# A change to a kernel

A Trainium2 kernel in raw Bass. Each change is traced through the code before it is run; then its result is given, and at the end why.

## The inputs

From the reference program:

~~~python
kernel_name = 'mk_decoder_preln_d2_seqx_r4_5e934d'
~~~

The reference program's inputs, by name, type and shape:

~~~text
x: float32 [8, 512, 256]
ctx_1024: float32 [8, 512, 256]
fside_BxSxS2_0: float32 [8, 512, 512]
mask_BxSxS2_ik1: int32 [8, 512, 512]
L0_attn_Wq: float32 [256, 256]
L0_attn_bq: float32 [256]
L0_attn_Wk: float32 [256, 256]
L0_attn_bk: float32 [256]
L0_attn_Wv: float32 [256, 256]
L0_attn_bv: float32 [256]
L0_attn_Wo: float32 [256, 256]
L0_attn_bo: float32 [256]
L0_xattn_w_q: float32 [256, 256]
L0_xattn_w_kv: float32 [512, 256]
L0_xattn_w_out: float32 [256, 256]
L0_xattn_b_out: float32 [256]
L0_ffn_w_gate: int32 [768, 256]
L0_ffn_w_up: int32 [768, 256]
L0_ffn_w_down: int32 [256, 768]
L1_attn_q_w: float32 [256, 256]
L1_attn_q_b: float32 [256]
L1_attn_kv_w: float32 [256, 512]
L1_attn_kv_b: float32 [512]
L1_attn_o_w: float32 [256, 256]
L1_attn_o_b: float32 [256]
L1_xattn_wq_k: float32 [256, 256]
L1_xattn_wq_b: float32 [256]
L1_xattn_wk_k: float32 [256, 256]
L1_xattn_wk_b: float32 [256]
L1_xattn_wv_k: float32 [256, 256]
L1_xattn_wv_b: float32 [256]
L1_xattn_wo_k: float32 [256, 256]
L1_xattn_wo_b: float32 [256]
L1_ffn_w1: float32 [1024, 256]
L1_ffn_w2: float32 [256, 1024]
~~~

## The kernel

This version passes the check below. Parts that the changes do not touch are left out, as marked.

~~~python
from contextlib import ExitStack
import numpy as np
import concourse.bass as bass
from concourse import mybir
from concourse.alu_op_type import AluOpType as ALU
ACT = mybir.ActivationFunctionType
AX = mybir.AxisListType
F32 = mybir.dt.float32
BF16 = mybir.dt.bfloat16
I32 = mybir.dt.int32
P = 128
B, S, D, H = 8, 512, 256, 16
DH = D // H
T = S // P
F = D // P
G = H // 4
# ... lines 17 to 19 left out
NPART = 6 * DH
R_POS = NPART
R_MAX = NPART + 2
K_MAX, K_ALL = NPART + 2, NPART + 5
Q_PARTS = (0, 0, 1, 1, 0, 2)
K_PARTS = (0, 1, 0, 1, 2, 0)
ISCALE = 1.0 / DH ** 0.5
NEG_CAUSAL = -float(2.0 ** 100)
NEG_MASK = 999292928.0 / ISCALE
MAGIC = 12582912.0
NW = 3
class Phase:
    def __init__(self, name, n, src, dst, causal=False, rope=False, cross=False, weighted=False):
        self.name, self.n, self.src, self.dst = name, n, src, dst
        self.causal, self.rope, self.cross, self.weighted = causal, rope, cross, weighted
        self.w = n % 2
    def q0(self, kt):
        return P * kt if self.causal else 0
    def keys(self, qt):
        return P * (qt + 1) if self.causal else S
# ... lines 40 to 90 stand in the diff
    def __init__(self, steps):
        self.n = {}
        total = {}
        for t, step in enumerate(steps):
            for item in order_of(step):
                kind = item[0]
                keys = [kind] + ["ring"] * (kind in RING_ITEMS)
                self.n[(t, item)] = {key: total.get(key, 0) for key in keys}
                for key in keys:
                    total[key] = total.get(key, 0) + 1
        self.total = total
    def ring(self, t, item):
        return self.n[(t, item)]["ring"]
    def count(self, t, item):
# ... lines 105 to 110 stand in the diff
            "probs_made values_made acc_saved inv_made neg1_made neg2_made neg3_made neg_made max_rows_in y_out "
            "mask_in0 mask_in1 mask_made g_in0 g_in1 g_in2 g_in3 pool_weighed dve_weighed slope_in").split()
    def __init__(self, nc, ctx, dram, group):
        self.nc, self.dram, self.group = nc, dram, group
        def sb(name, shape, dt):
# ... lines 116 to 125 left out
        self.tri_kq = sb("tri_kq", [P, P], BF16)
        self.diag = sb("diag", [P, P], BF16)
        self.qs = sb("qs", [P, 2, H, S], BF16)
        self.ks = sb("ks", [P, 2, H, S], BF16)
        self.v = sb("v", [P, 2, T, H, 32], F32)
        self.probs = sb("probs", [P, 2, 4, S], F32)
        self.xin = sb("xin", [P, T, D], F32)
# ... lines 133 to 158 left out
            self.diag2 = sb("diag2", [P, P], BF16)
            self.gT = sb("gT", [P, T, S], F32)
            self.maskT = sb("maskT", [P, 2, T, S], BF16)
# ... lines 162 to 167 left out
        self.sem = {name: ctx.enter_context(nc.semaphore(f"{name}_{group}")) for name in self.SEMS}
        self.setup_sem = [ctx.enter_context(nc.semaphore(f"setup{i}_{group}")) for i in range(3)]
    def setup(self, phases):
        nc, d, s = self.nc, self.dram, self.setup_sem
        loads, made, _ = s
        with nc.Block() as block:
            @block.sync
            def _(sp):
                n = 0
                def load(dst, src):
                    nonlocal n
                    sp.dma_start(dst, src).then_inc(loads, 16)
# ... lines 180 to 189 left out
                load(self.tri_kq[:], d["mats"][2])
                load(self.diag[:], d["mats"][3])
                if self.group == 0:
                    load(self.cos[:], d["rope"][0])
                    load(self.sin[:], d["rope"][1])
                else:
                    load(self.diag2[:], d["mats"][4])
                for par in range(2):
                    load(self.ks[R_POS:K_ALL, par, :, :], d["key_rows"])
                    load(self.qs[R_POS:R_MAX, par, :, :], d["slopes"][0])
                sp.wait_ge(loads, n)
            @block.vector
            def _(dve):
                nc.vector.memset(self.mhalf[:], -0.5).then_inc(made, 1)
                if self.group == 1:
                    nc.vector.memset(self.ones_right[:, 0:16], 0.0).then_inc(made, 1)
# ... lines 206 to 214 stand in the diff
        with nc.Block() as block:
            @block.sync
            def _(sp):
                self.sync_program(sp, steps, pl)
            @block.gpsimd
            def _(pool):
                self.pool_program(pool, steps, pl)
            @block.scalar
            def _(act):
                self.act_program(act, steps, pl)
            @block.vector
            def _(dve):
                self.dve_program(dve, steps, pl)
            @block.tensor
            def _(pe):
                self.pe_program(pe, steps, pl)
        self.clear(self.sem.values())
    def fill_wait(self, pe, k):
        if k >= NW:
            pe.wait_ge(self.sem[f"free{k % NW}"], k // NW)
    def filled_wait(self, eng, k):
        eng.wait_ge(self.sem["filled"], k + 1)
    def freed(self, ins, k):
        ins.then_inc(self.sem[f"free{k % NW}"], 1)
    def taken_wait(self, eng, pl, t, item):
        if pl.has(t, item):
            k = pl.ring(t, item)
            eng.wait_ge(self.sem[f"free{k % NW}"], k // NW + 1)
    def pe_past(self, eng, pl, t, item):
        if pl.has(t, item):
            eng.wait_ge(self.sem["filled"], pl.ring(t, item) + 1)
    def sync_program(self, sp, steps, pl):
        d, s = self.dram, self.sem
        news = [t for t, st in enumerate(steps) if st.new]
# ... lines 249 to 251 left out
        for t, st in enumerate(steps):
            if st.new:
                ph, b, par = st.new
                n = news.index(t)
                if n:
                    sp.wait_ge(s["xn_made"], n)
                    sp.wait_ge(s["xres_made"], n)
                sp.dma_start(self.xin[:], d[ph.src][b].rearrange("(t p) f -> p t f", p=P)).then_inc(s["x_in"], 16)
                if ph.cross:
                    self.pe_past(sp, pl, t - 1, ("v", 1))
                    sp.dma_start(self.ctxT[:], d["ctxT"][b].rearrange("(f p) c -> p f c", p=P)).then_inc(s["ctx_in"], 16)
                if self.group == 1:
                    if self.units_before(steps, t):
                        sp.wait_ge(s["values_made"], self.units_before(steps, t))
                    sp.dma_start(self.qs[R_POS:R_MAX, par, :, :], d["slopes"][1 if ph.n == 2 else 0]).then_inc(s["slope_in"], 16)
            if st.unit and st.unit[0].weighted and not (t and steps[t - 1].unit[0].weighted):
                for kt in range(T):
                    sp.dma_start(self.gT[:, kt, :], d["gT"][st.unit[1], kt * P:(kt + 1) * P, :]).then_inc(s[f"g_in{kt}"], 16)
                    g_n[kt] += 1
            for item in order_of(st):
                kind = item[0]
                if kind == "out" and item[1] == 1:
                    ph, b, par = st.tail
                    self.taken_wait(sp, pl, t, ("out", 1))
                    sp.dma_start(d[ph.dst][b].rearrange("(t p) f -> p t f", p=P), self.y[:]).then_inc(s["y_out"], 16)
                    y_n += 1
# ... lines 278 to 288 stand in the diff
                        sp.wait_ge(s["values_made"], self.units_before(steps, t))
                    stack = self.qs if x == "q" else self.ks
                    for j, part in enumerate(Q_PARTS if x == "q" else K_PARTS):
                        sp.dma_start(stack[DH * j:DH * j + DH, par, :, :],
                                     scr[part].rearrange("(h i) c -> i h c", i=DH)).then_inc(s[f"stack_{x}_in"], 16)
                elif kind == "mask":
                    ph, b, par = st.new
# ... lines 296 to 300 left out
                    src = (d["maskT"] if i < 4 else d["mask"])[b, (i % 4) * P:(i % 4 + 1) * P, :]
                    sp.dma_start(self.mask_raw[:, masks % 2, :], src).then_inc(s[f"mask_in{masks % 2}"], 16)
                    masks += 1
                elif kind == "negT":
                    ph, b, par = st.unit if item[1] == "unit" else st.new
                    n = pl.count(t, item)
                    self.taken_wait(sp, pl, t, item)
# ... lines 308 to 313 left out
                elif kind == "values" and st.unit[0].weighted and item[1] >= 12 and t + 1 < len(steps) \
                        and steps[t + 1].unit and steps[t + 1].unit[0].weighted:
                    kt = item[1] - 12
                    U = pl.count(t, ("weigh", item[1]))
                    sp.wait_ge(s["pool_weighed"], U + 1)
                    sp.wait_ge(s["dve_weighed"], U + 1)
                    sp.dma_start(self.gT[:, kt, :], d["gT"][steps[t + 1].unit[1], kt * P:(kt + 1) * P, :]).then_inc(s[f"g_in{kt}"], 16)
                    g_n[kt] += 1
        tot = pl.total
        if news:
            sp.wait_ge(s["x_in"], 16 * len(news))
# ... lines 325 to 327 left out
            sp.wait_ge(s["stack_q_in"], 96 * len(news))
            sp.wait_ge(s["stack_k_in"], 96 * len(news))
            if self.group == 1:
                sp.wait_ge(s["slope_in"], 16 * len(news))
        if tot.get("negT"):
            sp.wait_ge(s["max_rows_in"], 48 * tot["negT"])
        if y_n:
            sp.wait_ge(s["y_out"], 16 * y_n)
    def pool_program(self, pool, steps, pl):
        nc, s = self.nc, self.sem
        news = [t for t, st in enumerate(steps) if st.new]
        for t, st in enumerate(steps):
            for item in order_of(st):
                kind = item[0]
                if kind == "stats":
                    n = news.index(t)
                    pool.wait_ge(s["stats_made"], 2 * n + 2)
                    nc.gpsimd.tensor_scalar(self.veps[:], self.mv[:, :, 1], EPS, None, ALU.add).then_inc(s["eps_added"], 1)
                    pool.wait_ge(s["eps_added"], n + 1)
                    nc.gpsimd.tensor_tensor(self.rstd[:], self.veps[:], self.mhalf[:], ALU.pow).then_inc(s["rstd_made"], 1)
                elif kind == "xT" and item[1] == 1:
                    ph, b, par = st.new
                    if self.units_before(steps, t):
                        pool.wait_ge(s["values_made"], self.units_before(steps, t))
                    nc.gpsimd.memset(self.v[:, par, :, :, 16:32], 0.0 if ph.weighted else 1.0).then_inc(s["v_init"], 1)
# ... lines 353 to 367 left out
                elif kind == "res":
                    ph, b, par = st.new
                    self.taken_wait(pool, pl, t, ("out", 1))
# ... lines 371 to 373 left out
                elif kind == "weigh":
                    u = item[1]
                    U = pl.count(t, item)
                    kt = u % T
                    pool.wait_ge(s["probs_made"], 2 * (self.units_before(steps, t) + u) + 1)
                    pool.wait_ge(s[f"g_in{kt}"], 16 * self.g_loads(steps, t))
                    if U:
                        pool.wait_ge(s["values_made"], self.units_before(steps, t) + u)
                    nc.gpsimd.tensor_tensor(self.wprobs[:, 0:2, :], self.probs[:, u % 2, 0:2, :],
                                            self.gT[:, kt:kt + 1, :].broadcast_to([P, 2, S]), ALU.mult).then_inc(s["pool_weighed"], 1)
    def units_before(self, steps, t):
        return 16 * sum(bool(q.unit) for q in steps[:t])
    def g_loads(self, steps, t):
        return sum(bool(q.unit and q.unit[0].weighted) for q in steps[:t + 1])
    def act_program(self, act, steps, pl):
        nc, s = self.nc, self.sem
        masks = 0
        for t, st in enumerate(steps):
            for item in order_of(st):
# ... lines 393 to 407 stand in the diff
                    g = item[1]
                    self.pe_past(act, pl, t, ("gather", g - 1, "unit") if g else ("gather", G - 1, "tail"))
                    nc.scalar.activation(self.o_sum[:], self.acc[:], ACT.Copy).then_inc(s["acc_saved"], 1)
                elif kind == "turn":
                    k = pl.ring(t, item)
                    self.filled_wait(act, k)
                    self.pe_past(act, pl, t - 1, ("out", 1))
                    self.freed(nc.scalar.activation(self.oT[:, item[1], :], self.w[k % NW][:], ACT.Copy), k)
                elif kind == "xT":
                    k = pl.ring(t, item)
                    self.filled_wait(act, k)
                    self.pe_past(act, pl, t - 1, ("v", 1))
                    self.freed(nc.scalar.activation(self.xnT[:, item[1], :], self.w[k % NW][:], ACT.Copy), k)
                elif kind in ("q", "k"):
                    ph, b, par = st.new
                    k = pl.ring(t, item)
                    self.filled_wait(act, k)
                    if pl.has(t - 1, ("cast2", kind)):
                        act.wait_ge(s["part_made"], 2 * pl.count(t - 1, ("cast2", kind)) + 2)
# ... lines 427 to 429 left out
                elif kind == "cast1":
# ... lines 431 to 437 left out
                    else:
                        self.taken_wait(act, pl, t, (x, 0))
                        self.taken_wait(act, pl, t, (x, 1))
# ... lines 441 to 445 left out
                elif kind == "mask":
# ... lines 447 to 450 left out
                    if i == 0 and self.units_before(steps, t):
                        act.wait_ge(s["values_made"], self.units_before(steps, t))
# ... lines 453 to 468 left out
    def dve_program(self, dve, steps, pl):
        nc, s = self.nc, self.sem
        news = [t for t, st in enumerate(steps) if st.new]
        for t, st in enumerate(steps):
            for item in order_of(st):
                kind = item[0]
                if kind == "stats":
                    n = news.index(t)
                    dve.wait_ge(s["x_in"], 16 * (n + 1))
                    for qt in range(T):
                        ins = nc.vector.bn_stats(self.bn[:, qt, :], self.xin[:, qt, :])
                    ins.then_inc(s["stats_made"], 1)
                    dve.wait_ge(s["stats_made"], 2 * n + 1)
                    for qt in range(T):
                        ins = nc.vector.bn_aggr(self.mv[:, qt, :], self.bn[:, qt, :])
                    ins.then_inc(s["stats_made"], 1)
                elif kind == "norm":
                    n = news.index(t)
                    dve.wait_ge(s["rstd_made"], n + 1)
# ... lines 488 to 493 left out
                    ins.then_inc(s["xn_made"], 1)
                elif kind == "rope":
                    n = pl.count(t, item)
                    x = self.f32[item[1]]
                    self.taken_wait(dve, pl, t, (item[1], 0))
                    self.taken_wait(dve, pl, t, (item[1], 1))
# ... lines 500 to 507 left out
                elif kind == "v":
# ... lines 509 to 511 left out
                    if self.units_before(steps, t) and item[1] == 0:
                        dve.wait_ge(s["values_made"], self.units_before(steps, t))
                    r = item[1]
                    self.freed(nc.vector.tensor_tensor(
                        self.v[:, par, 2 * r:2 * r + 2, :, 0:DH],
                        self.w[k % NW][:].rearrange("p (t h i) -> p t h i", t=2, i=DH),
                        self.bias_v[:, ph.w:ph.w + 1, :].rearrange("p a (h i) -> p a h i", i=DH).broadcast_to([P, 2, H, DH]),
                        ALU.add), k)
                elif kind == "max":
                    _, who, h, qt = item
                    ph, b, par = st.unit if who == "unit" else st.new
                    k = pl.ring(t, item)
                    bank = self.w[k % NW]
                    place = (h // 4) % 2
                    self.filled_wait(dve, k)
                    if ph.weighted:
                        if who == "new":
                            dve.wait_ge(s["mask_made"], 8 * self.masked(steps, t))
                        ins = nc.vector.tensor_tensor_reduce(bank[:], bank[:], self.mneg[:, par, qt, :], 1.0, -3.0e38,
                                                             ALU.add, ALU.max, self.mx[:, place, qt, h % 4:h % 4 + 1])
                    else:
                        ins = nc.vector.tensor_reduce(self.mx[:, place, qt, h % 4:h % 4 + 1], bank[:, 0:ph.keys(qt)],
                                                      AX.X, ALU.max)
                    self.freed(ins, k)
# ... lines 536 to 545 stand in the diff
                    nc.vector.tensor_scalar(self.mp[:, pc, :, 0, :], self.mx[:, pc], -1.0, None, ALU.mult).then_inc(s["neg1_made"], 1)
                    dve.wait_ge(s["neg1_made"], n + 1)
                    nc.vector.scalar_tensor_tensor(out=self.mr[:, pc], in0=self.mx[:, pc], scalar=-1.0, in1=self.mp[:, pc, :, 0, :],
                                                   op0=ALU.mult, op1=ALU.subtract).then_inc(s["neg2_made"], 1)
                    dve.wait_ge(s["neg2_made"], n + 1)
# ... lines 551 to 554 left out
                elif kind == "gather":
                    g = item[1]
                    k = pl.ring(t, item)
                    n = pl.count(t, item)
                    bank = self.w[k % NW][:].rearrange("p (t h i) -> p t h i", t=T, i=32)
                    self.filled_wait(dve, k)
                    if n:
                        pk = self.gather_rings(pl)[n - 1]
                        dve.wait_ge(s[f"free{pk % NW}"], pk // NW + 1)
# ... lines 564 to 567 left out
                    self.freed(nc.vector.tensor_tensor(
                        self.o_norm[:, :, 64 * g:64 * g + 64].rearrange("p t (h i) -> p t h i", i=DH),
                        bank[:, :, :, 0:DH], self.inv[:, :, :, None].broadcast_to([P, T, 4, DH]), ALU.mult), k)
                elif kind == "out":
                    ph, b, par = st.tail
# ... lines 573 to 580 stand in the diff
                elif kind == "weigh":
                    u = item[1]
                    U = pl.count(t, item)
                    kt = u % T
                    dve.wait_ge(s["probs_made"], 2 * (self.units_before(steps, t) + u) + 2)
                    dve.wait_ge(s[f"g_in{kt}"], 16 * self.g_loads(steps, t))
                    if U:
                        dve.wait_ge(s["values_made"], self.units_before(steps, t) + u)
                    nc.vector.tensor_tensor(self.wprobs[:, 2:4, :], self.probs[:, u % 2, 2:4, :],
                                            self.gT[:, kt:kt + 1, :].broadcast_to([P, 2, S]), ALU.mult).then_inc(s["dve_weighed"], 1)
    def gather_rings(self, pl):
        return sorted(pl.ring(t, it) for (t, it) in pl.n if it[0] == "gather")
    def masked(self, steps, t):
        return sum(bool(q.new and q.new[0].weighted) for q in steps[:t + 1])
    def pe_program(self, pe, steps, pl):
        nc, s = self.nc, self.sem
        news = [t for t, st in enumerate(steps) if st.new]
        mm = nc.tensor.matmul
        for t, st in enumerate(steps):
            for item in order_of(st):
                kind = item[0]
                if kind in RING_ITEMS:
                    k = pl.ring(t, item)
# ... lines 604 to 632 stand in the diff
                    U = pl.count(t, item)
                    g, kt = u // T, u % T
                    q0 = ph.q0(kt)
                    pe.wait_ge(s["probs_made"], 2 * U + 2)
                    if u == 0:
                        self.taken_wait(pe, pl, t - 1, ("v", 0))
                        self.taken_wait(pe, pl, t - 1, ("v", 1))
                        if t and steps[t - 1].new:
                            pe.wait_ge(s["v_init"], news.index(t - 1) + 1)
                    if kt == 0 and U >= 4:
                        pe.wait_ge(s["acc_saved"], U // T)
                    if ph.weighted:
                        n = pl.count(t, ("weigh", u))
                        pe.wait_ge(s["pool_weighed"], n + 1)
                        pe.wait_ge(s["dve_weighed"], n + 1)
                    for hh in range(4):
                        out = self.acc[32 * hh:32 * hh + 32, q0:S]
# ... lines 650 to 657 left out
                    ins.then_inc(s["values_made"], 1)
                elif kind == "gather":
                    g, who = item[1], item[2]
                    if who == "unit" or t:
                        at = (t, ("save", g)) if who == "unit" else (t - 1, ("save", g))
                        if pl.has(*at):
                            pe.wait_ge(s["acc_saved"], pl.count(*at) + 1)
# ... lines 665 to 667 left out
                    ins.then_inc(s["filled"], 1)
                elif kind == "turn":
                    if item[1] == 0:
                        self.taken_wait(pe, pl, t, ("gather", G - 1, "tail"))
# ... lines 672 to 675 left out
                    ins.then_inc(s["filled"], 1)
                elif kind == "out":
                    ph = st.tail[0]
                    if item[1] == 0:
                        self.taken_wait(pe, pl, t, ("turn", 0))
                        self.taken_wait(pe, pl, t, ("turn", 1))
# ... lines 682 to 687 left out
                    ins.then_inc(s["filled"], 1)
                elif kind == "xT":
                    pe.wait_ge(s["xn_made"], news.index(t) + 1)
# ... lines 691 to 694 left out
                    ins.then_inc(s["filled"], 1)
                elif kind in ("q", "k", "v"):
                    ph = st.new[0]
                    m = "qkv".index(kind)
                    src = self.ctxT if ph.cross and kind != "q" else self.xnT
                    if kind == "q" and item[1] == 0:
                        self.taken_wait(pe, pl, t, ("xT", 0))
                        self.taken_wait(pe, pl, t, ("xT", 1))
                    if kind == "k" and item[1] == 0 and ph.cross:
                        pe.wait_ge(s["ctx_in"], 16 * sum(steps[i].new[0].cross for i in news if i <= t))
                    self.fill_wait(pe, k)
                    if kind == "v":
                        for j in range(2):
                            kt = 2 * item[1] + j
# ... lines 709 to 716 left out
                    ins.then_inc(s["filled"], 1)
                elif kind == "max":
                    _, who, h, qt = item
# ... lines 720 to 732 left out
                    ins.then_inc(s["filled"], 1)
                elif kind == "negT":
                    pe.wait_ge(s["neg_made"], pl.count(t, ("neg",) + item[1:]) + 1)
                    self.fill_wait(pe, k)
                    half = bank[0:12, 0:S // 2].bitcast(BF16)
# ... lines 738 to 740 left out
                    ins.then_inc(s["filled"], 1)
    def run(self, phases):
# ... lines 743 to 745 left out
        def at(i):
            return (seq[i][0], seq[i][1], i % 2) if 0 <= i < len(seq) else None
        def pair(i):
            self.block([Step(at(i + e - 2), at(i + e - 1), at(i + e)) for e in range(2)])
        for n, ph in enumerate(phases):
# ... lines 751 to 755 left out
FFN_NW = 8
def ffn_order(front, main, main_items):
# ... lines 758 to 760 left out
        for i, item in enumerate(front):
            spread[min(i, len(main_items)) if main else 0].append(item)
    items = []
    for i, item in enumerate(main_items if main else []):
        items += spread[i] + [item]
        spread[i] = []
    for rest in spread:
        items += rest
    return items
class Ffn:
    def __init__(self, nc, ctx, dram, tag, src, dst, sems):
        self.nc, self.ctx, self.dram, self.tag, self.src, self.dst = nc, ctx, dram, tag, src, dst
        self.ident = self.sb("ident", [P, P], F32)
        self.ident_b = self.sb("ident_b", [P, P], BF16)
        self.xin = self.sb("xin", [P, 2, T, D], F32)
        self.xn = self.sb("xn", [P, T, D], F32)
        self.y = self.sb("y", [P, T, D], F32)
        self.bn = self.sb("bn", [P, T, 6], F32)
        self.mv = self.sb("mv", [P, T, 2], F32)
        self.veps = self.sb("veps", [P, T], F32)
# ... lines 781 to 794 stand in the diff
            for item in items:
                ring = item[0] in self.RING
                self.n[(t, item)] = (total.get(item[0], 0), total.get("ring", 0))
                total[item[0]] = total.get(item[0], 0) + 1
                total["ring"] = total.get("ring", 0) + ring
        self.total = total
    def count(self, t, item):
        return self.n[(t, item)][0]
    def ring(self, t, item):
        return self.n[(t, item)][1]
    def fill_wait(self, pe, k):
        if k >= FFN_NW:
            pe.wait_ge(self.sem[f"free{k % FFN_NW}"], k // FFN_NW)
    def freed(self, ins, k):
        ins.then_inc(self.sem[f"free{k % FFN_NW}"], 1)
    def filled_wait(self, eng, k):
        eng.wait_ge(self.sem["filled"], k + 1)
    def taken_wait(self, eng, t, item):
        if (t, item) in self.n:
            k = self.ring(t, item)
            eng.wait_ge(self.sem[f"free{k % FFN_NW}"], k // FFN_NW + 1)
    def pe_past(self, eng, t, item):
        if (t, item) in self.n:
            eng.wait_ge(self.sem["filled"], self.ring(t, item) + 1)
    def block(self, steps):
        nc = self.nc
        orders = [ffn_order(self.FRONT if f else [], m, self.MAIN) for f, m in steps]
        self.place(orders)
        self.fronts = [t for t, st in enumerate(steps) if st[0]]
        with nc.Block() as block:
            @block.sync
            def _(sp):
                self.sync_program(sp, steps, orders)
            @block.gpsimd
            def _(pool):
                self.pool_program(pool, steps, orders)
            @block.scalar
            def _(act):
                self.act_program(act, steps, orders)
            @block.vector
            def _(dve):
                self.dve_program(dve, steps, orders)
            @block.tensor
            def _(pe):
                self.pe_program(pe, steps, orders)
# ... lines 840 to 849 stand in the diff
        for t, (front, main) in enumerate(steps):
            if front:
# ... lines 852 to 865 stand in the diff
        nc, s = self.nc, self.sem
        n = self.fronts.index(t)
        pool.wait_ge(s["stats_made"], 2 * n + 2)
        nc.gpsimd.tensor_scalar(self.veps[:], self.mv[:, :, 1], EPS, None, ALU.add).then_inc(s["eps_added"], 1)
        pool.wait_ge(s["eps_added"], n + 1)
        nc.gpsimd.tensor_tensor(self.rstd[:], self.veps[:], self.mhalf[:], ALU.pow).then_inc(s["rstd_made"], 1)
# ... lines 872 to 878 stand in the diff
        dve.wait_ge(s["stats_made"], 2 * n + 1)
        for qt in range(T):
            ins = nc.vector.bn_aggr(self.mv[:, qt, :], self.bn[:, qt, :])
        ins.then_inc(s["stats_made"], 1)
    def dve_norm(self, dve, t, par):
        nc, s = self.nc, self.sem
        n = self.fronts.index(t)
        dve.wait_ge(s["rstd_made"], n + 1)
        for qt in range(T):
            ins = nc.vector.tensor_scalar(self.xn[:, qt, :], self.xin[:, par, qt, :], self.mv[:, qt, 0:1],
                                          self.rstd[:, qt:qt + 1], ALU.subtract, ALU.mult)
        ins.then_inc(s["xn_made"], 1)
class GatedFfn(Ffn):
    SCALE = 1.0 / 127.0
    RING = ("xT", "gate", "up", "down")
    FRONT = [("stats",), ("norm",), ("xT", 0), ("xT", 1), ("part", 0), ("part", 1)]
# ... lines 895 to 910 left out
    def setup(self):
        nc, d = self.nc, self.dram
        loads, made = self.setup_sem
        with nc.Block() as block:
            @block.sync
            def _(sp):
# ... lines 917 to 922 left out
            def _(dve):
# ... lines 924 to 928 left out
            def _(act):
# ... lines 930 to 934 left out
        for t, items in enumerate(orders):
# ... lines 936 to 944 left out
    def act_program(self, act, steps, orders):
        nc, s = self.nc, self.sem
        for t, items in enumerate(orders):
            for item in items:
# ... lines 949 to 956 left out
                elif kind == "part":
                    n = self.fronts.index(t)
                    par = steps[t][0][1]
                    if item[1] == 0:
                        self.taken_wait(act, t, ("xT", 0))
                        self.taken_wait(act, t, ("xT", 1))
# ... lines 963 to 966 left out
                elif kind == "gate":
                    n = self.count(t, item)
                    self.filled_wait(act, k)
                    if n >= 2:
                        pt, pitem = self.nth("up", n - 2)
                        self.taken_wait(act, pt, pitem)
                    self.freed(nc.scalar.activation(self.silu[:, n % 2, :], self.w[k % FFN_NW][:], ACT.Silu, scale=self.SCALE), k)
    def nth(self, kind, n):
        return next(key for key, (c, _) in self.n.items() if key[1][0] == kind and c == n)
    def dve_program(self, dve, steps, orders):
        nc, s = self.nc, self.sem
        for t, items in enumerate(orders):
            for item in items:
                kind = item[0]
                k = self.ring(t, item)
                if kind == "stats":
                    self.dve_stats(dve, t, steps[t][0][1])
                elif kind == "norm":
                    self.pe_past(dve, t - 1, ("xT", 1))
                    self.dve_norm(dve, t, steps[t][0][1])
                elif kind == "up":
                    n = self.count(t, item)
                    self.filled_wait(dve, k)
                    self.taken_wait(dve, t, ("gate", item[1]))
                    if item[1] == 0:
                        self.pe_past(dve, t - 1, ("down", 1))
                    self.freed(nc.vector.scalar_tensor_tensor(out=self.hT[:, item[1], :], in0=self.w[k % FFN_NW][:], scalar=self.SCALE,
                                                              in1=self.silu[:, n % 2, :], op0=ALU.mult, op1=ALU.mult), k)
                elif kind == "down":
# ... lines 996 to 1003 stand in the diff
    def pe_program(self, pe, steps, orders):
        nc, s = self.nc, self.sem
        mm = nc.tensor.matmul
        for t, items in enumerate(orders):
            for item in items:
# ... lines 1009 to 1011 left out
                k = self.ring(t, item)
                bank = self.w[k % FFN_NW]
                if kind == "xT":
                    pe.wait_ge(s["xn_made"], self.fronts.index(t) + 1)
# ... lines 1016 to 1018 left out
                elif kind in ("gate", "up"):
                    if t and item == ("gate", 0):
                        pe.wait_ge(s["part_made"], 2 * (self.fronts.index(t - 1) + 1))
# ... lines 1022 to 1028 left out
                elif kind == "down":
                    if item[1] == 0:
                        for h in range(NH0):
                            self.taken_wait(pe, t, ("up", h))
# ... lines 1033 to 1038 left out
                ins.then_inc(s["filled"], 1)
class TernaryFfn(Ffn):
    RING = ("xT", "hid", "hT", "out")
# ... lines 1042 to 1071 left out
    def setup(self):
# ... lines 1073 to 1075 left out
        with nc.Block() as block:
            @block.sync
            def _(sp):
# ... lines 1079 to 1083 left out
            def _(pe):
# ... lines 1085 to 1087 left out
            def _(dve):
# ... lines 1089 to 1110 left out
        for t, items in enumerate(orders):
# ... lines 1112 to 1114 left out
    def act_program(self, act, steps, orders):
        nc, s = self.nc, self.sem
        for t, items in enumerate(orders):
            for item in items:
# ... lines 1119 to 1125 left out
                elif kind == "hid":
                    par = steps[t][1][1]
                    qt, half = item[1:]
# ... lines 1129 to 1132 left out
                    self.freed(nc.scalar.activation(self.h[:, n % 2, half * S:(half + 1) * S], self.w[k % FFN_NW][:], ACT.Gelu,
                                                    scale=self.xback[:, par, qt:qt + 1]), k)
# ... lines 1135 to 1142 left out
        return next(key for key, (c, _) in self.n.items() if key[1][0] == kind and c == n)
    def dve_program(self, dve, steps, orders):
        nc, s = self.nc, self.sem
        for t, items in enumerate(orders):
            for item in items:
# ... lines 1148 to 1153 left out
                elif kind == "xmax":
                    n = self.fronts.index(t)
                    par = steps[t][0][1]
                    dve.wait_ge(s["xn_made"], n + 1)
# ... lines 1158 to 1162 left out
                    if t and steps[t - 1][1]:
                        self.taken_wait(dve, t - 1, ("hid", T - 1, 1))
# ... lines 1165 to 1176 left out
                elif kind == "hmax":
# ... lines 1178 to 1181 left out
                    self.taken_wait(dve, t, ("hid", qt, 0))
                    self.taken_wait(dve, t, ("hid", qt, 1))
                    if n >= 2:
                        pt, pitem = self.nth("out", n - 2)
                        self.taken_wait(dve, pt, pitem)
# ... lines 1187 to 1198 left out
                        pt, pitem = self.nth("hT", n - 2)
                        self.pe_past(dve, pt, pitem)
                    nc.vector.tensor_scalar(self.hq[:, pc], self.h[:, pc], MAGIC, 127.0, ALU.subtract, ALU.min).then_inc(s["hq_made"], 1)
                elif kind == "out":
                    par = steps[t][1][1]
# ... lines 1204 to 1211 stand in the diff
        nc, s = self.nc, self.sem
        mm = nc.tensor.matmul
        for t, items in enumerate(orders):
            for item in items:
# ... lines 1216 to 1218 left out
                k = self.ring(t, item)
                bank = self.w[k % FFN_NW]
                if kind == "xT":
                    pe.wait_ge(s["xq_made"], self.fronts.index(t) + 1)
                    self.fill_wait(pe, k)
                    half = bank[:, 0:S // 2].bitcast(BF16)
                    for qt in range(T):
                        ins = nc.tensor.transpose(half[:, qt * P:(qt + 1) * P], self.xq[:, qt, item[1] * P:(item[1] + 1) * P], self.ident_b[:])
                elif kind == "hid":
                    qt, half = item[1:]
                    par = steps[t][1][1]
                    if qt == 0 and half == 0:
                        self.taken_wait(pe, t - 1, ("xT", 0))
                        self.taken_wait(pe, t - 1, ("xT", 1))
# ... lines 1233 to 1243 left out
                elif kind == "out":
                    n = self.count(t, item)
                    self.taken_wait(pe, t, ("hT", item[1]))
# ... lines 1247 to 1249 left out
                ins.then_inc(s["filled"], 1)
# ... lines 1251 to 1317 left out
~~~

## The check

Each version is built for the chip and then run in the instruction-level simulator with its race detector on. The run must end, and the outputs must be finite and agree with the reference within bounds. A version can fail by a data race, a semaphore race, a deadlock, NaN or inf, wrong values, a read of memory that it has not written, or a refusal by the build. The simulator fills memory that was never written with NaN and refuses most reads of bytes that still belong to an earlier tile. The race detector takes semaphore waits and drains, with what follows from them, as order. Queue order serves between TensorE's matmuls and transposes, except in the row-tile case below; on another engine it does not order a compute instruction's write after an earlier compute instruction's read, whatever the distance. It also counts as data races, when nothing orders them, two engines on one PSUM bank and 32-partition quadrant, reads included; two matmuls from different row tiles of one tiling mode into one bank and quadrant; and two Pool instructions in which different Q7 cores both read or both write the same 16 partitions, the cores being counted from each operand's start partition. A wait on an engine's compute instruction covers its earlier compute instructions. Most reads of SBUF or PSUM bytes last written under another tensor's name are refused, padding included.

## Change 1, to the kernel above

~~~diff
--- before.py
+++ after.py
@@ -40,51 +40,63 @@
 class Step:
     def __init__(self, tail, unit, new):
         self.tail, self.unit, self.new = tail, unit, new
+EARLY_HEADS = 6
+SLOTS = G * T
+def max_items(who, h):
+    return [("max", who, h, qt) for qt in range(T)]
 def order_of(step):
-    side = [[] for _ in range(17)]
+    side = [[] for _ in range(SLOTS + 1)]
+    maxima = [[] for _ in range(SLOTS)]
+    if step.unit:
+        for h in range(EARLY_HEADS, H):
+            maxima[h - EARLY_HEADS] = max_items("unit", h)
+            if h % 4 == 3:
+                side[h - EARLY_HEADS + 1] += [("neg", "unit", h // 4), ("negT", "unit", h // 4)]
+        for g in range(G - 1):
+            side[T * g + 5] += [("gather", g, "unit")]
     if step.tail:
         side[0] += [("gather", G - 1, "tail")]
         side[1] += [("turn", 0), ("turn", 1)]
         side[2] += [("out", 0), ("out", 1)]
-    if step.unit:
-        for g in (2, 3):
-            for i in range(4):
-                side[4 * (g - 2) + i] += [("max", "unit", 4 * g + h, i) for h in range(4)]
-            side[4 * (g - 2) + 4] += [("neg", "unit", g)]
-            side[4 * (g - 2) + 4] += [("negT", "unit", g)]
-        for g in range(G - 1):
-            side[4 * g + 5] += [("gather", g, "unit")]
     if step.new:
         ph = step.new[0]
-        side[0] = [("stats",)] + side[0]
-        side[0] += [("norm",)]
+        rope = {x: [("rope", x)] * ph.rope for x in "qk"}
+        side[0] = [("stats",)] + side[0] + [("norm",)]
         side[1] += [("xT", 0), ("xT", 1)]
-        side[2] += [("q", 0), ("q", 1)]
-        side[3] += [("res",)]
-        side[3] += [("rope", "q")] * ph.rope + [("cast1", "q"), ("k", 0), ("k", 1)]
-        side[4] += [("rope", "k")] * ph.rope + [("cast2", "q")]
-        side[5] += [("v", 0), ("cast1", "k")]
-        side[6] += [("v", 1), ("cast2", "k")]
+        if ph.cross:
+            side[1] += [("k", 0), ("k", 1)]
+            side[2] += [("cast1", "k"), ("q", 0), ("q", 1)]
+            side[3] += [("cast2", "k"), ("cast1", "q")]
+            side[4] += [("cast2", "q")]
+        else:
+            side[2] += [("q", 0), ("q", 1)]
+            side[3] += rope["q"] + [("cast1", "q"), ("k", 0), ("k", 1)]
+            side[4] += [("cast2", "q")] + rope["k"] + [("cast1", "k")]
+            side[5] += [("cast2", "k")]
+        side[6] += [("res",), ("v", 0)]
+        side[7] += [("v", 1)]
         if ph.weighted:
-            for i in range(4):
-                side[3 + i] += [("mask", i), ("mask", 4 + i)]
-        for g in (0, 1):
-            for i in range(4):
-                side[8 + 4 * g + i] += [("max", "new", 4 * g + h, i) for h in range(4)]
-            side[12 + 4 * g] += [("neg", "new", g), ("negT", "new", g)]
+            for i in range(T):
+                side[4 + i] += [("mask", i), ("mask", T + i)]
+        for h in range(EARLY_HEADS):
+            maxima[SLOTS - EARLY_HEADS + h] = max_items("new", h)
+            if h % 4 == 3:
+                side[SLOTS - EARLY_HEADS + h + 1] += [("neg", "new", h // 4), ("negT", "new", h // 4)]
     items = []
-    for u in range(17):
-        if step.unit and u < 16:
-            items.append(("scores", u))
-        items += side[u] if u < 16 else []
+    for u in range(SLOTS + 1):
+        m = maxima[u] if u < SLOTS else []
+        if step.unit and u < SLOTS:
+            items += [("scores", u, 0)] + m[:1] + [("scores", u, 1)] + m[1:2]
+        else:
+            items += m[:2]
+        items += side[u] + m[2:3]
         if step.unit and u >= 1:
             if step.unit[0].weighted:
                 items.append(("weigh", u - 1))
             items.append(("values", u - 1))
             if (u - 1) % T == T - 1:
                 items.append(("save", (u - 1) // T))
-        if u == 16:
-            items += side[16]
+        items += m[3:]
     return items
 RING_ITEMS = ("gather", "turn", "out", "max", "negT", "xT", "q", "k", "v")
 class Places:
@@ -105,6 +117,11 @@
         return self.n[(t, item)][item[0]]
     def has(self, t, item):
         return (t, item) in self.n
+def clear_all(nc, sems):
+    numbers = sorted(s.num for s in sems)
+    assert numbers == list(range(numbers[0], numbers[0] + len(numbers)))
+    nc.sync.sem_clear(range(numbers[0], numbers[-1] + 1))
+    nc.all_engine_barrier()
 class Attention:
     SEMS = ("x_in ctx_in stats_made rstd_made eps_added xn_made xres_made v_init filled free0 free1 free2 "
             "rope_turned rope_sin rope_cos rope_made cast_made part_made parts_out stack_q_in stack_k_in scores_made "
@@ -206,9 +223,7 @@
                     nc.vector.memset(self.ones_right[:, 16:32], 1.0).then_inc(made, 1)
         self.clear(s)
     def clear(self, sems):
-        for s in sems:
-            self.nc.sync.sem_clear(s)
-        self.nc.all_engine_barrier()
+        clear_all(self.nc, sems)
     def block(self, steps):
         nc = self.nc
         pl = Places(steps)
@@ -278,11 +293,11 @@
                 elif kind == "cast2":
                     ph, b, par = st.new
                     x = item[1]
-                    n = 2 * news.index(t) + (x == "k")
+                    n = pl.count(t, item)
                     sp.wait_ge(s["part_made"], 2 * n + 2)
                     scr = d[f"scr_{x}"]
-                    if n >= 2:
-                        sp.wait_ge(s[f"stack_{x}_in"], 96 * (n // 2))
+                    if news.index(t):
+                        sp.wait_ge(s[f"stack_{x}_in"], 96 * news.index(t))
                     sp.dma_start(scr.rearrange("a (f p) c -> p a f c", p=P), self.parts[:]).then_inc(s["parts_out"], 16)
                     sp.wait_ge(s["parts_out"], 16 * (n + 1))
                     if self.units_before(steps, t):
@@ -393,15 +408,14 @@
                 kind = item[0]
                 if kind == "scores":
                     ph, b, par = st.unit
-                    u = item[1]
-                    U = pl.count(t, item)
+                    _, u, half = item
+                    U = pl.count(t, item) // 2
                     q0 = ph.q0(u % T)
-                    for half in range(2):
-                        act.wait_ge(s["scores_made"], 2 * U + half + 1)
-                        if U >= 2:
-                            act.wait_ge(s["values_made"], U - 1)
-                        nc.scalar.activation(self.probs[:, u % 2, 2 * half:2 * half + 2, q0:S], self.e[half][:, :, q0:S],
-                                             ACT.Exp, scale=ISCALE).then_inc(s["probs_made"], 1)
+                    act.wait_ge(s["scores_made"], 2 * U + half + 1)
+                    if U >= 2:
+                        act.wait_ge(s["values_made"], U - 1)
+                    nc.scalar.activation(self.probs[:, u % 2, 2 * half:2 * half + 2, q0:S], self.e[half][:, :, q0:S],
+                                         ACT.Exp, scale=ISCALE).then_inc(s["probs_made"], 1)
                 elif kind == "save":
                     n = pl.count(t, item)
                     act.wait_ge(s["values_made"], pl.count(t, ("values", 4 * item[1] + 3)) + 1)
@@ -536,10 +550,8 @@
                 elif kind == "neg":
                     _, who, g = item
                     n = pl.count(t, item)
-                    last = pl.ring(t, ("max", who, 4 * g + 3, 3))
-                    for i in range(3):
-                        k = last - i
-                        dve.wait_ge(s[f"free{k % NW}"], k // NW + 1)
+                    for qt in range(T):
+                        self.taken_wait(dve, pl, t, ("max", who, 4 * g + 3, qt))
                     pc = g % 2
                     if n >= 2:
                         dve.wait_ge(s["max_rows_in"], 48 * (n - 1))
@@ -573,8 +585,9 @@
                     r = item[1]
                     k = pl.ring(t, item)
                     self.filled_wait(dve, k)
-                    if t and r == 0 and steps[t - 1].tail:
-                        dve.wait_ge(s["y_out"], 16)
+                    before = sum(bool(q.tail) for q in steps[:t])
+                    if before and r == 0:
+                        dve.wait_ge(s["y_out"], 16 * before)
                     self.freed(nc.vector.tensor_tensor(
                         self.y[:, 2 * r:2 * r + 2, :], self.w[k % NW][:].rearrange("p (t f) -> p t f", t=2),
                         self.xres[:, par, 2 * r:2 * r + 2, :], ALU.add), k)
@@ -604,29 +617,28 @@
                     bank = self.w[k % NW]
                 if kind == "scores":
                     ph, b, par = st.unit
-                    u = item[1]
-                    U = pl.count(t, item)
+                    _, u, half = item
+                    U = pl.count(t, item) // 2
                     g, kt = u // T, u % T
                     q0 = ph.q0(kt)
-                    at = (t - 1, ("negT", "new", g)) if g < 2 else (t, ("negT", "unit", g))
+                    at = (t - 1, ("negT", "new", g)) if 4 * g + 3 < EARLY_HEADS else (t, ("negT", "unit", g))
                     if kt == 0 and pl.has(*at):
                         pe.wait_ge(s["max_rows_in"], 48 * (pl.count(*at) + 1))
                     if u == 0 and ph.weighted and t and self.masked(steps, t - 1):
                         pe.wait_ge(s["mask_made"], 8 * self.masked(steps, t - 1))
-                    for half in range(2):
-                        if U:
-                            pe.wait_ge(s["probs_made"], 2 * (U - 1) + half + 1)
-                        for hh in range(2):
-                            h = 4 * g + 2 * half + hh
-                            out = self.e[half][:, hh, :]
-                            more = ph.weighted or ph.causal
-                            ins = mm(out[:, q0:S], self.ks[0:K_ALL, par, h, kt * P:(kt + 1) * P],
-                                     self.qs[0:K_ALL, par, h, q0:S], start=True, stop=not more)
-                            if ph.causal:
-                                ins = mm(out[:, q0:q0 + P], self.diag[:], self.tri_kq[:], start=False, stop=True)
-                            if ph.weighted:
-                                ins = mm(out, self.diag2[:], self.maskT[:, par, kt, :], start=False, stop=True)
-                        ins.then_inc(s["scores_made"], 1)
+                    if U:
+                        pe.wait_ge(s["probs_made"], 2 * (U - 1) + half + 1)
+                    for hh in range(2):
+                        h = 4 * g + 2 * half + hh
+                        out = self.e[half][:, hh, :]
+                        more = ph.weighted or ph.causal
+                        ins = mm(out[:, q0:S], self.ks[0:K_ALL, par, h, kt * P:(kt + 1) * P],
+                                 self.qs[0:K_ALL, par, h, q0:S], start=True, stop=not more)
+                        if ph.causal:
+                            ins = mm(out[:, q0:q0 + P], self.diag[:], self.tri_kq[:], start=False, stop=True)
+                        if ph.weighted:
+                            ins = mm(out, self.diag2[:], self.maskT[:, par, kt, :], start=False, stop=True)
+                    ins.then_inc(s["scores_made"], 1)
                 elif kind == "values":
                     ph, b, par = st.unit
                     u = item[1]
@@ -781,14 +793,12 @@
         self.mhalf = self.sb("mhalf", [P, T], F32)
         self.rstd = self.sb("rstd", [P, T], F32)
         self.w = [ctx.enter_context(nc.psum_tensor(f"bank{i}_{tag}", [P, S], F32)) for i in range(FFN_NW)]
-        names = "x_in stats_made rstd_made eps_added xn_made filled y_out".split() + [f"free{i}" for i in range(FFN_NW)] + sems
+        names = "x_in0 x_in1 stats_made rstd_made eps_added xn_made filled y_out".split() + [f"free{i}" for i in range(FFN_NW)] + sems
         self.sem = {n: ctx.enter_context(nc.semaphore(f"{n}_{tag}")) for n in names}
     def sb(self, name, shape, dt):
         return self.ctx.enter_context(self.nc.sbuf_tensor(f"{name}_{self.tag}", shape, dt))
     def clear(self, sems):
-        for s in sems:
-            self.nc.sync.sem_clear(s)
-        self.nc.all_engine_barrier()
+        clear_all(self.nc, sems)
     def place(self, orders):
         self.n, total = {}, {}
         for t, items in enumerate(orders):
@@ -840,10 +850,9 @@
         self.clear(self.sem.values())
     def run(self):
         self.setup()
-        self.block([((0, 0), None)])
-        with self.nc.Fori(0, B // 2 - 1) as j:
-            self.block([((2 * j + e + 1, 1 - e), (2 * j + e, e)) for e in range(2)])
-        self.block([((B - 1, 1), (B - 2, 0)), (None, (B - 1, 1))])
+        def at(i):
+            return (i, i % 2) if 0 <= i < B else None
+        self.block([(at(i), at(i - 1)) for i in range(B + 1)])
     def sync_program(self, sp, steps, orders):
         d, s = self.dram, self.sem
         nf = ny = 0
@@ -852,14 +861,14 @@
                 b, par = front
                 if t and steps[t - 1][1]:
                     self.taken_wait(sp, t - 1, self.LAST)
-                sp.dma_start(self.xin[:, par], d[self.src][b].rearrange("(t p) f -> p t f", p=P)).then_inc(s["x_in"], 16)
+                sp.dma_start(self.xin[:, par], d[self.src][b].rearrange("(t p) f -> p t f", p=P)).then_inc(s[f"x_in{nf % 2}"], 16)
                 nf += 1
             if main:
                 self.taken_wait(sp, t, self.LAST)
                 sp.dma_start(d[self.dst][main[0]].rearrange("(t p) f -> p t f", p=P), self.y[:]).then_inc(s["y_out"], 16)
                 ny += 1
-        if nf:
-            sp.wait_ge(s["x_in"], 16 * nf)
+        for i in range(min(nf, 2)):
+            sp.wait_ge(s[f"x_in{i}"], 16 * ((nf - i + 1) // 2))
         if ny:
             sp.wait_ge(s["y_out"], 16 * ny)
     def pool_rstd(self, pool, t):
@@ -872,7 +881,7 @@
     def dve_stats(self, dve, t, par):
         nc, s = self.nc, self.sem
         n = self.fronts.index(t)
-        dve.wait_ge(s["x_in"], 16 * (n + 1))
+        dve.wait_ge(s[f"x_in{n % 2}"], 16 * (n // 2 + 1))
         for qt in range(T):
             ins = nc.vector.bn_stats(self.bn[:, qt, :], self.xin[:, par, qt, :])
         ins.then_inc(s["stats_made"], 1)
@@ -996,8 +1005,9 @@
                     par = steps[t][1][1]
                     r = item[1]
                     self.filled_wait(dve, k)
-                    if t and r == 0 and steps[t - 1][1]:
-                        dve.wait_ge(s["y_out"], 16)
+                    before = sum(bool(m) for _, m in steps[:t])
+                    if before and r == 0:
+                        dve.wait_ge(s["y_out"], 16 * before)
                     self.freed(nc.vector.scalar_tensor_tensor(out=self.y[:, 2 * r:2 * r + 2, :], in0=self.w[k % FFN_NW][:].rearrange("p (t f) -> p t f", t=2),
                                                               scalar=self.SCALE, in1=self.xin[:, par, 2 * r:2 * r + 2, :],
                                                               op0=ALU.mult, op1=ALU.add), k)
@@ -1204,8 +1214,9 @@
                     qt = item[1]
                     n = self.count(t, item)
                     self.filled_wait(dve, k)
-                    if t and qt == 0 and steps[t - 1][1]:
-                        dve.wait_ge(s["y_out"], 16)
+                    before = sum(bool(m) for _, m in steps[:t])
+                    if before and qt == 0:
+                        dve.wait_ge(s["y_out"], 16 * before)
                     self.freed(nc.vector.scalar_tensor_tensor(out=self.y[:, qt, :], in0=self.w[k % FFN_NW][:, 0:D], scalar=self.hst[:, n % 2, 4:5],
                                                               in1=self.xin[:, par, qt, :], op0=ALU.mult, op1=ALU.add), k)
     def pe_program(self, pe, steps, orders):
~~~

### Trace

1. Hunks in order.
- `order_of`: `scores` split in halves; maxima per head; `EARLY_HEADS = 6`; k/cast/res/v/mask slots moved; touches the ring of 3 banks, `mx`, `mp`, `qs`.
- `clear_all`: one ranged `sem_clear`.
- SP `cast2`: `n` from `pl.count`, `stack_*_in`.
- ACT `scores`: one half; `probs`, `probs_made`.
- DVE `neg`: `taken_wait` on four maxima.
- DVE `out`: `y_out` cumulative.
- PE `scores`: one half; `max_rows_in` source.
- Ffn: `x_in0/x_in1`, one block of 9 steps, `y_out` in `down` and ternary `out`.

2. Is each max row ready before its scores? Unit heads 6..15 take slots 0..9. Head 7 gives `neg`/`negT` of group 1 at side[2], head 11 group 2 at side[6], head 15 group 3 at side[10]. Scores of groups 1, 2, 3 start at u = 4, 8, 12. Group 0's new heads take slots 10..13, with `neg` at side[14]. `4 * g + 3 < EARLY_HEADS` holds for g = 0 only, so g = 0 looks at `negT new` of t-1 and the others at `negT unit` of t. New heads 4 and 5 (slots 14, 15) stay in `mx` until `neg unit 1` next step. Consistent.

3. Can `mx` be overwritten early? Place is `(h // 4) % 2`. Place 1: heads 4,5 (old step), 6,7, read at side[2]; heads 12..15 at slots 6..9, read at side[10]; new 4,5 at slots 14,15. Place 0: heads 8..11 at slots 2..5, read at side[6]; new 0..3 at 10..13. Each read precedes the next write in DVE order. DVE order alone does not settle write-after-read, but `dve.wait_ge(s["neg1_made"], n + 1)` and `dve.wait_ge(s["neg2_made"], n + 1)` cover both readers of `mx`. At a block edge the end of the block separates them. Closed.

4. Does `neg` still see all inputs? It waits on the frees of head 4g+3, qt 0..3; heads before it are earlier DVE instructions, and a wait covers those. For `mp[:, pc]`, the order is unit 1, 2, 3, new 0: pc = 1, 0, 1, 0, alternating across steps too, so neg n-2 is the previous user and `48 * (n - 1)` is the exact count.

5. Can two `negT` groups mix increments of `max_rows_in`? In one step, PE waits for new 0 at u=0, before negT unit 1 at side[2]; for unit 1 at u=4, before side[6]; for unit 2 at u=8, before side[10]; for unit 3 at u=12, before side[14]. The next transposes sit behind PE's wait, so only one set of three DMAs is in flight. The shared-semaphore warning of the Trainium skill's DMA page, that a later DMA's partial completions can fill an earlier wait, is met by this.

6. Scores halves. Counts run 2U and 2U+1, so `// 2` gives U. First: U=0, ACT waits `scores_made` 1 then 2. Middle, U=5 half 1: PE waits `probs_made >= 10`, ACT `scores_made >= 12` and `values_made >= 4`, which frees `probs[:, 1]` from u=3. Last, U=31: PE waits 61 and 62, ACT 63 and 64. `values` waits `2U+2`. Order at a slot is scores(u,0), m0, scores(u,1), m1, side, m2, weigh(u-1) if the phase is weighted, values(u-1), save, m3; `values` u-2 sits in slot u-1, so no ACT wait points forward.

7. Could the ring of 3 deadlock? All engines walk the same list. A bank k waits for free k-3, whose consumer stands earlier in the list. The maxima need only `filled`. ACT's xT, q, k come after both exponentials of that slot, and PE issues those scores earlier too. The m0 between halves is read by DVE only. `gather g` at side[4g+5] follows `save g` at slot 4g+4; `values` of the next group follows and waits `acc_saved`. No printed wait points to a later item.

8. Cross order: k before q. k reads `ctxT` and waits `ctx_in`; q,0 waits both `xT` frees. For the next step ACT's `xT` waits `pe_past` on v,1, which is after q on PE, so `xnT` is safe. `cast2` now counts k=0, q=1 in a first cross step, and `pl.count` gives `part_made >= 2`, then 4; ACT's reuse wait takes the same count. `stack_x_in` is per x, 96 per new, so `96 * news.index(t)` is the previous load. The cast producers at lines 431 to 445 are left out; the printed counters agree with the order. Self keeps q then k: cast1 q, cast2 q, cast1 k, cast2 k.

9. Moved `res`, `v`, masks. `res` waits `out,1` taken before writing `xres[par]`; SP's next `xin` load waits `xres_made`. v,1 at slot 7 precedes the next step's `taken_wait` on v. Masks end at slot 7, and new maxima start at 10 with `mask_made` waited; unit heads 6,7 next step inherit that DVE wait. ("max","new",0,0) is still the first new maximum.

10. `clear_all` needs consecutive numbers: `SEMS` are entered in one comprehension and so are the setup semaphores. Whether numbering is consecutive is not printed; nothing shown interleaves an allocation.

11. Ffn single block. at(0)=(0,0), a true tuple. Step 0: front only; step 8: main only. New neighbours: `norm` of step 0 is followed directly by `stats` of step 1, where a block end stood. Does `bn_aggr` of step 1 race with `norm` 0 reading `mv`? `dve.wait_ge(s["stats_made"], 2 * n + 1)` waits for step 1's `bn_stats`, later than norm 0 on DVE, so it covers it. `bn_stats` 1 over `bn_aggr` 0: norm 0 waited `rstd_made`, behind `stats_made >= 2`. Pool's `veps`/`rstd` at step 1 wait `stats_made >= 4`, after norm 0. `xn`: `pe_past(dve, t - 1, ("xT", 1))`. Closed.

12. `xin[:, par]` at step t was last read by the main of step t-1, and SP waits its LAST. `x_in0` gets 16 at loads 0, 2, 4, 6; DVE wants `16 * (n // 2 + 1)`: n=0 gives 16, n=5 on `x_in1` gives 48, n=7 gives 64. SP's end wait with nf=8 is 64 and 64. Load n+2 follows LAST of the main using load n, so never two in flight per semaphore. At step 8 there is no front; `part_made` at gate 0 uses `fronts.index(7)`, giving 16.

13. `y_out`: step t has t-1 earlier mains, so 16(t-1): 0 at t=1, 112 at t=8; SP issues a store only after LAST, itself behind that wait. Attention's version gives 16 in a two-step block, as before. The other t-1 hazards (`up` on `down,1`, ternary `hid`) are relative to the previous step, so longer blocks do not alter them.

14. Forecast: no fault found in printed lines. The riskiest new access is step 1's `bn_aggr` write of `mv` without a block end after `norm` 0, closed by the `stats_made` wait on `2 * n + 1`. Remaining doubt lies in the left-out cast and ternary lines and in the contiguity assertion. The version should pass.

Verdict before the run: it passes the check (chance of passing: 82 in 100).

### Result

The version passed the check.

## Why change 1 passed

A near version failed with a semaphore race:

~~~text
SemaphoreRace: DVE (I-8170) waits for semaphore $145 x_in_gated >= 16, which can be met by SP (I-7833) (incremented it to 16) and also by SP (I-7834) (incremented it to 32): on hardware the wait may pass after either.
~~~

From that version to this one:

~~~diff
--- before.py
+++ after.py
@@ -794,5 +794,5 @@
         self.rstd = self.sb("rstd", [P, T], F32)
         self.w = [ctx.enter_context(nc.psum_tensor(f"bank{i}_{tag}", [P, S], F32)) for i in range(FFN_NW)]
-        names = "x_in stats_made rstd_made eps_added xn_made filled y_out".split() + [f"free{i}" for i in range(FFN_NW)] + sems
+        names = "x_in0 x_in1 stats_made rstd_made eps_added xn_made filled y_out".split() + [f"free{i}" for i in range(FFN_NW)] + sems
         self.sem = {n: ctx.enter_context(nc.semaphore(f"{n}_{tag}")) for n in names}
     def sb(self, name, shape, dt):
@@ -862,5 +862,5 @@
                 if t and steps[t - 1][1]:
                     self.taken_wait(sp, t - 1, self.LAST)
-                sp.dma_start(self.xin[:, par], d[self.src][b].rearrange("(t p) f -> p t f", p=P)).then_inc(s["x_in"], 16)
+                sp.dma_start(self.xin[:, par], d[self.src][b].rearrange("(t p) f -> p t f", p=P)).then_inc(s[f"x_in{nf % 2}"], 16)
                 nf += 1
             if main:
@@ -868,6 +868,6 @@
                 sp.dma_start(d[self.dst][main[0]].rearrange("(t p) f -> p t f", p=P), self.y[:]).then_inc(s["y_out"], 16)
                 ny += 1
-        if nf:
-            sp.wait_ge(s["x_in"], 16 * nf)
+        for i in range(min(nf, 2)):
+            sp.wait_ge(s[f"x_in{i}"], 16 * ((nf - i + 1) // 2))
         if ny:
             sp.wait_ge(s["y_out"], 16 * ny)
@@ -882,5 +882,5 @@
         nc, s = self.nc, self.sem
         n = self.fronts.index(t)
-        dve.wait_ge(s["x_in"], 16 * (n + 1))
+        dve.wait_ge(s[f"x_in{n % 2}"], 16 * (n // 2 + 1))
         for qt in range(T):
             ins = nc.vector.bn_stats(self.bn[:, qt, :], self.xin[:, par, qt, :])
~~~

The easiest place to break was the input load of the gated FFN. The change replaces the separate blocks with one block of nine steps, so the loads of steps 0 and 1 now stand in the same block. Step 0 has no main, so `if t and steps[t - 1][1]:` gives step 1's load no wait, and both loads can be in flight together.

The near version counted both on `x_in`. Its message says that `x_in_gated >= 16` can be met by SP (I-7833) and also by SP (I-7834); these are likely the loads of steps 0 and 1. The DVE wait is likely that of the first `dve_stats`.

`then_inc(s[f"x_in{nf % 2}"], 16)` with the matching wait `16 * (n // 2 + 1)` separates them. Load n next shares a semaphore with load n+2, which waits for `self.LAST` of step n+1, the main that used load n.

In the kernel before the change the first block held one load, in each block of the loop the second load waited for the first step's main, and the last block held one load, so one semaphore was enough. The deciding rule is in the message, and the Trainium skill's DMA page agrees: one semaphore per in-flight slot.

On a chip. No chip run of this version is shown, and a pass in the simulator leaves that open.

The trace in hindsight. The forecast was right. Step 12 decided it: it recounts correctly to 48 for n=5 and 64 for n=7, and states "never two in flight per semaphore". It leaves unsaid that loads 0 and 1 overlap, which is why the split is needed.

Step 11 says `norm` of step 0 is "followed directly by `stats` of step 1"; for the ternary FFN the printed DVE branch `xmax` belongs to the front as well and waits for `xn_made`, so it comes between them.

Step 14 calls the `mv` write the "riskiest new access"; the two-step blocks before the change already ran `norm` and then the next `stats` without a block end. The new exposure was the pair of loads.

Step 7 says that the maxima "need only `filled`"; in a weighted phase the new maxima also wait for `mask_made`. The masks stand in slots 4 to 7 and the new maxima from slot 10, so that wait does not point forward and the step's conclusion holds.

The pass settles step 10's contiguity doubt and, in the simulator, step 8's left-out cast lines.

To carry over. When blocks are merged so that loads once separated by a block end share one, find the first step whose guard on the previous step is skipped, and check that no wait meant for only one of the two loads then in flight is on a semaphore that both count on.
